# A change to a kernel

A Trainium2 kernel in raw Bass. Each change is traced through the code before it is run; then its result is given, and at the end why.

## The inputs

From the reference program:

~~~python
kernel_name = 'mk_seq_postln_d1_jaxref_r8_6c5482'
~~~

The reference program's inputs, by name, type and shape:

~~~text
L0_attn_x: float32 [32, 256, 128]
L0_attn_W_attn: float32 [384, 128]
L0_attn_W_proj: float32 [128, 128]
L0_attn_lora_attn_A: float32 [128, 64]
L0_attn_lora_attn_B: float32 [64, 384]
L0_attn_lora_proj_A: float32 [128, 64]
L0_attn_lora_proj_B: float32 [64, 128]
L0_attn_bn_gamma: float32 [384]
L0_attn_bn_beta: float32 [384]
L0_ffn_router_ln_scale: float32 [128]
L0_ffn_router_ln_bias: float32 [128]
L0_ffn_router_w: float32 [8, 128]
L0_ffn_router_b: float32 [8]
L0_ffn_expert_ln_scale: float32 [8, 128]
L0_ffn_expert_ln_bias: float32 [8, 128]
L0_ffn_w1: float32 [8, 512, 128]
L0_ffn_b1: float32 [8, 512]
L0_ffn_w2: float32 [8, 128, 512]
L0_ffn_b2: float32 [8, 128]
~~~

## The kernel

This version passes the check below. Parts that the changes do not touch are left out, as marked.

~~~python
from contextlib import ExitStack
import concourse.bass as bass
from concourse import mybir
F32 = mybir.dt.float32
BF16 = mybir.dt.bfloat16
F16 = mybir.dt.float16
I32 = mybir.dt.int32
U32 = mybir.dt.uint32
ALU = mybir.AluOpType
ACT = mybir.ActivationFunctionType
AXX = mybir.AxisListType.X
P = 128
MASKED = -1e30
EPS_BN = 1e-5
EPS_POST = 1e-5
EPS_FFN = 1e-6
class Progress:
    def __init__(self, eng, sem):
        self.eng, self.sem, self.base, self.n = eng, sem, 0, 0
    def did(self, ins):
        ins.then_inc(self.sem, 1)
        self.n += 1
    def settle(self):
        self.eng.wait_ge(self.sem, self.base + self.n)
def wait(eng, sem, value):
    if isinstance(value, int) and value <= 0:
        return
    eng.wait_ge(sem, value)
def run_steps(eng, step, total, unroll, front, back, progress=None, per_step=0):
    loops = (total - front - back) // unroll
    for k in range(front):
        step(k, k % unroll, k // unroll, k)
    if loops:
        start = progress.n if progress else 0
        with eng.Fori(0, loops) as i:
            if progress:
                progress.base = eng.snap(i * (unroll * per_step))
            for j in range(front, front + unroll):
                step(eng.snap(i * unroll + j), j % unroll, eng.snap(i + j // unroll), None)
            if progress:
                assert progress.n - start == unroll * per_step, (progress.n - start, unroll * per_step)
        if progress:
            progress.base, progress.n = 0, start + loops * unroll * per_step
    for k in range(front + loops * unroll, total):
        step(k, k % unroll, k // unroll, k)
def build(nc, x, w_attn, w_proj, la_a, la_b, lp_a, lp_b, gamma, beta, r_ls, r_lb, r_w, r_b,
          e_ls, e_lb, w1, b1, w2, b2, out):
    NB, T, C = x.shape
    E, H, _ = w1.shape
    R = la_a.shape[1]
    HC = H // P
    NTOK = NB * T
    NT = NTOK // P
    TPB = T // P
    CAP = NTOK + P
    DUMMY = E * CAP
    NB0 = 22
    NG = 2 * E
    NTILE = 2 * NT + NG
# ... lines 60 to 62 left out
    queue = nc.dram_tensor("queue", [DUMMY + NG * P, P], F32, kind="Internal").ap()
    yrows = nc.dram_tensor("yrows", [NTILE * P, P], F32, kind="Internal").ap()
    with ExitStack() as ctx:
        def sb(name, shape, dt=F32):
            return ctx.enter_context(nc.sbuf_tensor(name, shape, dt))
        def sem(name):
            return ctx.enter_context(nc.semaphore(name))
        bank = [ctx.enter_context(nc.psum_tensor(f"bank{i}", [P, 512], F32)) for i in range(8)]
        xT = sb("xT", [P, NTOK])
        x_all = sb("x_all", [P, NT, P])
        w1T = sb("w1T", [P, E, H])
        w2T = sb("w2T", [P, E, HC, P])
# ... lines 75 to 81 left out
        def carver(region):
            used = [0]
            def carve(shape):
                n, at = 1, used[0]
                for d in shape[1:]:
                    n *= d
                used[0] += n
                assert used[0] <= region.shape[1]
                names = "abcd"[:len(shape) - 1]
                return region[:, at:at + n].rearrange(f"p ({' '.join(names)}) -> p {' '.join(names)}",
                                                      **dict(zip(names, shape[1:])))
            return carve
        late = carver(xT)
        ident = sb("ident", [P, P])
        ident_b = sb("ident_b", [P, P], BF16)
        mask_b = sb("mask_b", [P, P], BF16)
        before = sb("before", [P, P], F16)
        not_before = sb("not_before", [P, P], F16)
        ones_h = sb("ones_h", [P, P], F16)
        ones = sb("ones", [P, P])
        ones_b = sb("ones_b", [P, P], BF16)
        zeros = sb("zeros", [P, P])
        inv_c = sb("inv_c", [1, P])
# ... lines 105 to 107 left out
        s_const, s_par, s_go = sem("s_const"), sem("s_par"), sem("s_go")
        s_pe, s_dve, s_act, s_pool = sem("s_pe"), sem("s_dve"), sem("s_act"), sem("s_pool")
        CH, RING = 4, 4
        NCH = NT // CH
        xin = sb("xin", [P, RING, CH, 132])
        s_xin = [sem(f"s_xin{i}") for i in range(RING)]
        s_t1, s_cp1 = sem("s_t1"), sem("s_cp1")
        s_ev = [sem("s_ev_act"), sem("s_ev_dve")]
        x_chunks = x.rearrange("b t c -> (b t) c").rearrange("(n j p) c -> n p j c", j=CH, p=P)
        wa = sb("wa", [P, 3, P])
        wp = sb("wp", [P, P])
        aA, aB = sb("aA", [P, R]), sb("aB", [R, 3 * P])
        pA, pB = sb("pA", [P, R]), sb("pB", [R, P])
        gb = sb("gb", [P, 2, 3])
        rls, rlb = sb("rls", [P, 1]), sb("rlb", [P, 1])
        rwT, rb = sb("rwT", [P, E]), sb("rb", [1, E])
        aAT, pAT = sb("aAT", [R, P]), sb("pAT", [R, P])
        wm = sb("wm", [P, 3, P])
        wmT = sb("wmT", [P, 3 * P])
        wn = sb("wn", [P, 3, P])
        cov = sb("cov", [P, P + 1])
        mu_row, nmu_row = sb("mu_row", [1, P]), sb("nmu_row", [1, P])
        scr3 = sb("scr3", [P, 3, P])
        bn = sb("bn", [P, 5, 3])
        s_bnv, s_bnl, s_bnr, s_cv = [sem(n) for n in ("s_bnv", "s_bnl", "s_bnr", "s_cv")]
        wpmT = sb("wpmT", [P, P])
        wp2T = sb("wp2T", [P, P])
        tv_bc = sb("tv_bc", [P, P])
        MT = sb("MT", [P, P])
# ... lines 137 to 141 left out
        rl_bc = sb("rl_bc", [P, P])
        rl_d = sb("rl_d", [P, 1])
        RW = sb("RW", [P, E])
        w_rows = sb("w_rows", [P, 2 * E * H])
        w1n = w_rows[:, 0:E * H].rearrange("p (e k d) -> p e k d", e=E, k=HC)
        w2n = w_rows[:, E * H:2 * E * H].rearrange("p (e h) -> p e h", e=E)
        after_weights = carver(w_rows)
        b1r = sb("b1r", [E * HC, P])
        b1c = sb("b1c", [P, E * HC])
        ls_bc, ld_bc = sb("ls_bc", [P, E * P]), sb("ld_bc", [P, E * P])
        w1s = sb("w1s", [P, HC, P])
        w1k = sb("w1k", [P, HC])
        s_w = [sem("s_w0"), sem("s_w1")]
        s_b1, s_b1t, s_b1c, s_ls, s_ld, s_w1p, s_wt, s_wc = [sem(n) for n in (
            "s_b1", "s_b1t", "s_b1c", "s_ls", "s_ld", "s_w1p", "s_wt", "s_wc")]
        U = 4
# ... lines 158 to 205 left out
        XR = 4
# ... lines 207 to 227 left out
        N_PARAM = 12
        s_own_dve, s_own_pool = sem("s_own_dve"), sem("s_own_pool")
        def own_wait(eng, s_own):
            eng.sem_inc(s_own, 1)
        out_v = out.rearrange("b (j p) c -> b p j c", p=P)
        s_x1, s_b2 = sem("s_x1"), sem("s_b2")
        zero_col = sb("zero_col", [P, 1])
        def x_row(b, t):
            return x_all[:, bass.ds(b * TPB + t, 1), :].rearrange("p a c -> p (a c)")
        block = ctx.enter_context(nc.Block())
        @block.sync
        def _(sp):
            def load_chunk(c, slot):
                sp.dma_start(xin[:, slot, :, 0:P], x_chunks[c]).then_inc(s_xin[slot], 16)
            def load_expert(e, slot, use):
                wait(sp, s_w[slot], use * 32)
                sp.dma_start(w1n[:, bass.ds(e, 1)].rearrange("p a k d -> p (a k) d"),
                             w1[e].rearrange("(k p) d -> p k d", p=P)).then_inc(s_w[slot], 16)
                sp.dma_start(w2n[:, bass.ds(e, 1)].rearrange("p a h -> p (a h)"), w2[e]).then_inc(s_w[slot], 16)
            for c in range(RING):
                load_chunk(c, c)
            sp.dma_start(b1r[:], b1.rearrange("e (k p) -> (e k) p", p=P)).then_inc(s_b1, 16)
            sp.dma_start(ls_bc[:], e_ls.rearrange("e d -> (e d)").partition_broadcast(P)).then_inc(s_ls, 16)
            sp.dma_start(ld_bc[:], e_lb.rearrange("e d -> (e d)").partition_broadcast(P)).then_inc(s_ls, 16)
            for e in range(2):
                load_expert(e, e, 0)
            with nc.allow_non_contiguous_dma(reason="small parameters, transposed"):
                for dst, src in ((wa[:], w_attn.rearrange("(i a) c -> i a c", a=3)), (wp[:], w_proj),
                                 (aA[:], la_a), (aB[:], la_b), (pA[:], lp_a), (pB[:], lp_b),
                                 (gb[:, 0, :], gamma.rearrange("(a p) -> p a", p=P)),
                                 (gb[:, 1, :], beta.rearrange("(a p) -> p a", p=P)),
                                 (rls[:], r_ls.unsqueeze(1)), (rlb[:], r_lb.unsqueeze(1)),
                                 (rb[:], r_b.unsqueeze(0)), (rwT[:], r_w.rearrange("e d -> d e"))):
                    sp.dma_start(dst, src).then_inc(s_par, 16)
            sp.dma_start(b2_bc[:], b2.rearrange("e d -> (e d)").partition_broadcast(P)).then_inc(s_go, 16)
            with sp.Fori(1, NCH // RING) as i:
                for j in range(RING):
                    sp.wait_ge(s_t1, i * RING + (j - RING + 1))
                    sp.wait_ge(s_cp1, i * RING + (j - RING + 1))
                    load_chunk(i * RING + j, j)
                    if j < 2:
                        load_expert(sp.snap(i * 2 + j), j, i)
            wait(sp, s_const, 1)
            sp.dma_start(queue[DUMMY:DUMMY + NG * P, :].rearrange("(a p) c -> p a c", p=P),
                         zeros[:, :].unsqueeze(1).to_broadcast([P, NG, P])).then_inc(s_zero, 16)
            sp.wait_ge(s_pad, 1)
            for e in range(E):
                end = sp.value_load(ends_i[0:1, e:e + 1], min_val=e * CAP, max_val=e * CAP + NTOK)
                sp.dma_start(queue[bass.ds(end, P), :], zeros[:]).then_inc(s_padd, 16)
            for q in range(U):
                sp.wait_ge(s_scat[q], 16 * 2 * TPB * (NB // U))
            sp.wait_ge(s_padd, 16 * E)
            sp.wait_ge(s_zero, 16)
            sp.wait_ge(s_tab, 1)
            def load_rows(j, slot):
                wait(sp, s_gt, j - XR + 1)
                row = sp.value_load(tab_row[0:1, bass.ds(j, 1)], min_val=0, max_val=DUMMY + (NG - 1) * P)
                sp.dma_start(xg[:, slot], queue[bass.ds(row, P), :]).then_inc(s_xg[slot], 16)
            run_steps(sp, lambda k, slot, use, known: load_rows(k, slot), NTILE, XR, XR, 0)
            with sp.Fori(0, NB) as b:
                sp.wait_ge(s_os, b + 1)
                sp.dma_start(out_v[b], x_all[:, bass.ds(b * TPB, TPB), :]).then_inc(s_out, 16)
            sp.wait_ge(s_out, 16 * NB)
        @block.gpsimd
        def _(pool):
# ... lines 293 to 345 left out
            pool.sem_inc(s_b2, 1)
            def scatter_step(b, q, use, known):
                wait(pool, s_pos, b + 1)
                own_wait(pool, s_own_pool)
                for t in range(TPB):
                    for c in range(2):
                        pool.indirect_dma_start(
                            out=queue, out_offset=bass.IndirectOffsetOnAxis(pos_i[:, q, t, c:c + 1], 0),
                            in_=xh[:, q, t, :], in_offset=None).then_inc(s_scat[q], 16)
            run_steps(pool, scatter_step, NB, U, 0, 0)
            def gather_step(b, r, n_tiles):
                wait(pool, s_comb, b - U + 1)
                pool.tensor_copy(yidx[:, r], ypos[:, bass.ds(b * TPB, TPB), :]).then_inc(s_yi, 1)
                wait(pool, s_yi, b + 1)
                own_wait(pool, s_own_pool)
                for t in range(TPB):
                    for c in range(2):
                        pool.indirect_dma_start(
                            out=gy[:, r, t, c, :], out_offset=None, in_=yrows[0:n_tiles * P, :],
                            in_offset=bass.IndirectOffsetOnAxis(yidx[:, r, t, c:c + 1], 0)).then_inc(s_gy[r], 16)
# ... lines 366 to 372 left out
        s_fold_pe, s_fold_dve = sem("s_fold_pe"), sem("s_fold_dve")
        @block.tensor
        def _(pe):
            mm, tr = pe.matmul, pe.transpose
            pe.wait_ge(s_const, 1)
            gram = bank[7][:, 0:P + 1]
            def gram_zero(start):
                return mm(gram, zeros[:], xin[:, 0, 0, 0:P + 1], start=start, stop=not start)
            pe.wait_ge(s_xin[0], 16)
            gram_zero(True)
            def chunk_step(k, q, use, known):
                pe.wait_ge(s_xin[q], use * 16 + 16)
                wait(pe, s_ev[q % 2], use * 2 + q // 2)
                for t in range(CH):
                    tr(bank[q % 2][:, t * P:(t + 1) * P], xin[:, q, t, 0:P], ident[:])
                for t in range(CH):
                    last = mm(gram, xin[:, q, t, 0:P], xin[:, q, t, 0:P + 1], start=False, stop=False)
                last.then_inc(s_t1, 1)
                if known == 0:
                    pe.wait_ge(s_b1, 16)
                    tr(bank[6][:, 0:E * HC], b1r[:], ident[0:E * HC, 0:E * HC]).then_inc(s_b1t, 1)
            run_steps(pe, chunk_step, NCH, RING, RING, 0)
            gram_zero(False)
            groups = iter(range(2 * E))
            def transpose_weights(n):
                for g in [next(groups) for _ in range(n)]:
                    e, which = g // 2, g % 2
                    if which == 0:
                        pe.wait_ge(s_w1p, e + 1)
                        pe.wait_ge(s_w[e % 2], 32 * (e // 2 + 1))
                    wait(pe, s_wc, g - 2)
                    for h in range(HC):
                        last = tr(bank[4 + g % 3][:, h * P:(h + 1) * P],
                                  w1n[:, e, h, :] if which == 0 else w2n[:, e, h * P:(h + 1) * P], ident[:])
                    last.then_inc(s_wt, 1)
            def round_opens(r):
                wait(pe, s_fold_dve, r)
            pe.wait_ge(s_par, 16 * N_PARAM)
            for h in range(2):
                pe.wait_ge(s_ev[h], NCH // 2)
            tr(bank[0][0:R, 0:P], aA[:], ident[:])
            tr(bank[0][0:R, P:2 * P], pA[:], ident[:]).then_inc(s_fold_pe, 1)
            transpose_weights(1)
            round_opens(1)
            mm(bank[1][:, 0:3 * P], aAT[:], aB[:], start=True, stop=True)
            mm(bank[2][:, 0:P], wp[:], ident[:], start=True, stop=False)
            mm(bank[2][:, 0:P], pB[:], pAT[:], start=False, stop=True)
            mm(bank[3][0:1, 0:P], cov[:, P:P + 1], ident[:], start=True, stop=True).then_inc(s_fold_pe, 1)
            transpose_weights(2)
            round_opens(2)
            for a in range(3):
                tr(bank[0][:, a * P:(a + 1) * P], wm[:, a, :], ident[:])
            mm(bank[3][:, P:2 * P], nmu_row[:], mu_row[:], start=True, stop=True)
            mm(bank[2][:, P:2 * P], wp[:], wpmT[:], start=True, stop=True).then_inc(s_fold_pe, 1)
            transpose_weights(1)
            round_opens(3)
            for g in range(3):
                tr(bank[0][:, g * P:(g + 1) * P], wmT[:, g * P:(g + 1) * P], ident[:])
            for g in range(3):
                last = mm(bank[1][:, g * (P + 1):(g + 1) * (P + 1)], wmT[:, g * P:(g + 1) * P], cov[:],
                          start=True, stop=True)
            last.then_inc(s_fold_pe, 1)
            transpose_weights(8)
            round_opens(4)
            mm(bank[2][:, 0:P], wn[:, 0, :], wn[:, 1, :], start=True, stop=True)
            mm(bank[2][:, P:P + 1], wn[:, 1, :], bn[:, 2, 0:1], start=True, stop=True)
            mm(bank[3][:, 0:P], wn[:, 2, :], wp2T[:], start=True, stop=True)
            mm(bank[3][:, P:2 * P], tv_bc[:], wp2T[:], start=True, stop=True)
            mm(bank[3][:, 2 * P:2 * P + E], rl_bc[:], rwT[:], start=True, stop=False)
            mm(bank[3][:, 2 * P:2 * P + E], inv_c[:], rb[:], start=False, stop=True).then_inc(s_fold_pe, 1)
            transpose_weights(4)
            round_opens(5)
            pe.wait_ge(s_wc, 2 * E)
            tally = bank[7][:, 0:TPB * E]
            logits = bank[5][:, T:T + TPB * E]
            def add(t, weights, m, **kw):
                return mm(bank[7][:, t * E:(t + 1) * E], weights[:], m, skip_group_check=True, **kw)
            mm(tally, ones_h[:], base_h[:].rearrange("p t e -> p (t e)"), start=True, stop=False,
               skip_group_check=True)
            def rank_rest(s):
                for t in range(TPB):
                    add(t, not_before, m_sum[:, s, t, :], start=False, stop=False)
                return add(0, ones_h, m_sum[:, s, 1, :], start=False, stop=False)
            def z_and_v(b, s, q):
                pe.wait_ge(s_xts, b + 1)
                wait(pe, s_zs, b)
                mm(bank[0][:, 0:T], MT[:], xTs[:, s, :], start=True, stop=True).then_inc(s_z, 1)
                if isinstance(b, int) and b == 0:
                    pe.wait_ge(s_cv, 1)
                wait(pe, s_vs, b)
                for t in range(TPB):
                    o = bank[1][:, t * P:(t + 1) * P]
                    mm(o, ones_b[:], cv3[:], start=True, stop=False)
                    last = mm(o, xTs[:, s, t * P:(t + 1) * P], wvvT[:], start=False, stop=True)
                last.then_inc(s_v, 1)
            def scores(b, s):
                pe.wait_ge(s_zs, b + 1)
                wait(pe, s_p, b - 1)
                sc = bank[2 + s]
                mm(sc[:, 0:P], ident_b[:], mask_b[:], start=True, stop=False)
                mm(sc[:, 0:P], zT[:, s, 0:P], xTs[:, s, 0:P], start=False, stop=True)
                mm(sc[:, P:2 * P], zT[:, s, P:T], xTs[:, s, 0:P], start=True, stop=True)
                mm(sc[:, 2 * P:3 * P], ident_b[:], mask_b[:], start=True, stop=False)
                mm(sc[:, 2 * P:3 * P], zT[:, s, P:T], xTs[:, s, P:T], start=False, stop=True).then_inc(s_sc, 1)
            def attend_step(k, q, use, known):
                has = {d: known is None or 0 <= known - d < NB for d in (-1, 1, 3, 4)}
# ... lines 479 to 481 left out
                if has[1]:
# ... lines 483 to 539 left out
            def ffn_step(k, q, use, known):
                if known is None or known >= 2:
                    e = pe.value_load(tab_e[0:1, bass.ds(k - 2, 1)], min_val=0, max_val=E - 1)
                if known is None or known < NTILE:
                    pe.wait_ge(s_xg[q], use * 16 + 16)
                    wait(pe, s_gts, k - 1)
                    tr(bank[q % 2][:, 0:P], xg[:, q, :], ident[:]).then_inc(s_gt, 1)
                if known is None or 0 <= known - 1 < NTILE:
                    j, s = k - 1, (q - 1) % 2
# ... lines 549 to 568 left out
        def _(act):
            def cp(out_, in_, bias=0.0):
                return act.activation(out_, in_, ACT.Identity, bias=bias)
            act.preload_act_table_set("natural_log_exp_and_others")
            act.wait_ge(s_const, 1)
            with act.Fori(0, NCH // 2) as i:
                act.wait_ge(s_t1, i * 2 + 1)
                cp(xT[:, bass.ds(i * (2 * CH * P), CH * P)], bank[0][:]).then_inc(s_ev[0], 1)
            for g in range(2 * E):
                act.wait_ge(s_wt, g + 1)
                dst = w2T[:, g // 2].rearrange("p h d -> p (h d)") if g % 2 else w1T[:, g // 2, :]
                cp(dst, bank[4 + g % 3][:], bias=zero_col[:]).then_inc(s_wc, 1)
                if g == 3:
                    act.wait_ge(s_bnv, 1)
                    act.activation(bn[:, 3, :], bn[:, 0, :], ACT.Ln, bias=eps_bn[:]).then_inc(s_bnl, 1)
                    act.wait_ge(s_bnl, 1)
                    act.activation(bn[:, 1, :], bn[:, 3, :], ACT.Exp, scale=-0.5).then_inc(s_bnr, 1)
            for h in range(2):
                act.wait_ge(s_ev[h], NCH // 2)
            act.wait_ge(s_fold_dve, 5)
            def copy_xT(b, s):
                wait(act, s_sc, b - 1)
                cp(xTs[:, s, :], xT[:, bass.ds(b * T, T)]).then_inc(s_xts, 1)
            def copy_z_v(b, q):
                act.wait_ge(s_z, b + 1)
                wait(act, s_sc, b - 1)
                cp(zT[:, q % 2, :], bank[0][:, 0:T], bias=u_z[:]).then_inc(s_zs, 1)
                act.wait_ge(s_v, b + 1)
                wait(act, s_y, b - U + 1)
                cp(vs[:, q % U].rearrange("p t c -> p (t c)"), bank[1][:, 0:T]).then_inc(s_vs, 1)
            def attend_step(k, q, use, known):
                has = {d: known is None or 0 <= known - d < NB for d in (-2, -1, 0, 1, 2, 3)}
                if known == 0:
# ... lines 602 to 604 left out
                if has[0]:
# ... lines 606 to 611 left out
                    act.activation(pr[:, s, 1:3, :].rearrange("p t c -> p (t c)"), bank[2 + s][:, P:3 * P], ACT.Exp,
                                   bias=nmax[:, s, 1:2], accum_out=rsum[:, q % U, 1:2]).then_inc(s_p, 1)
                if has[1]:
                    b, s = k - 1, (q - 1) % 2
                    act.wait_ge(s_pt, b + 1)
                    wait(act, s_y, b - 1)
                    cp(prT[:, s].rearrange("p t c -> p (t c)"), bank[4][:, 0:3 * P]).then_inc(s_pts, 1)
                if has[-1]:
                    copy_z_v(k + 1, q + 1)
                if has[3]:
                    b, s = k - 3, (q - 3) % 2
                    act.wait_ge(s_xht, b + 1)
                    wait(act, s_lg, b - 1)
                    cp(xhT[:, s].rearrange("p t c -> p (t c)"), bank[6][:, 0:T], bias=one_col[:]).then_inc(s_xhts, 1)
                if has[-2]:
                    copy_xT(k + 2, q % 2)
# ... lines 628 to 639 left out
            run_steps(act, attend_step, NB + 3, U, 5, 3)
            act.wait_ge(s_gd, 1)
            act.activation(gates[:, :, 1], gd[:], ACT.Exp).then_inc(s_ge, 1)
            def ffn_step(k, q, use, known):
                if known is None or known < NTILE:
                    act.wait_ge(s_gt, k + 1)
                    wait(act, s_h, k - 1)
                    cp(xgT[:, q % 2, :], bank[q % 2][:, 0:P], bias=one_col[:]).then_inc(s_gts, 1)
                if known is None or known >= 3:
                    j, slot = k - 3, (q - 3) % XR
                    act.wait_ge(s_yy, j + 1)
                    wait(act, s_yo[slot], (use if q == 3 else use - 1) * 16)
                    cp(ysb[:, slot, :], bank[4 + (q - 3) % 2][:, 0:P], bias=zero_col[:]).then_inc(s_ys, 1)
                if known is None or 0 <= known - 1 < NTILE:
                    j, s = k - 1, (q - 1) % 2
# ... lines 655 to 662 left out
            act.preload_act_table_set("natural_log_exp_and_others")
            def rsqrt_act(out_, ln_, neg_var, done):
                act.activation(ln_, neg_var, ACT.Ln, bias=eps_col[:], scale=-1.0).then_inc(s_ln7, 1)
                act.wait_ge(s_ln7, done + 1)
                act.activation(out_, ln_, ACT.Exp, scale=-0.5).then_inc(s_r7, 1)
            def norm(b, t, scale, shift):
                return act.activation(x_row(b, t), x_row(b, t), ACT.Identity, bias=shift, scale=scale)
# ... lines 670 to 672 left out
            with act.Fori(0, NB0) as b:
# ... lines 674 to 676 left out
                last.then_inc(s_os, 1)
            def norm_step(n, s, use, known):
                b = n + NB0
                mine = neg_mv[:, bass.ds(b * TPB, TPB), :]
# ... lines 681 to 693 left out
        def _(v):
            pg = Progress(v, s_dve)
            def op(ins):
                pg.did(ins)
            v.wait_ge(s_const, 1)
            def copy_chunk(c):
                v.wait_ge(s_t1, c * 2 + 2)
                v.tensor_copy(xT[:, bass.ds(c * (2 * CH * P) + CH * P, CH * P)], bank[1][:]).then_inc(s_ev[1], 1)
            def fold_expert(e, q, use):
                def of_expert(bc):
                    return bc[:, bass.ds(e * P, P)].unsqueeze(1).to_broadcast([P, HC, P])
                w = w1n[:, bass.ds(e, 1)].rearrange("p a k d -> p (a k) d")
                v.wait_ge(s_w[q], use * 32 + 32)
                op(v.tensor_tensor(w1s[:], w, of_expert(ld_bc), ALU.mult))
                op(v.tensor_tensor(w, w, of_expert(ls_bc), ALU.mult))
                pg.settle()
                op(v.tensor_reduce(w1k[:], w1s[:], AXX, ALU.add))
                pg.settle()
                op(v.scalar_tensor_tensor(out=w1k[:], in0=w1k[:], scalar=1.0 / C, in1=b1c[:, bass.ds(e * HC, HC)],
                                          op0=ALU.mult, op1=ALU.add))
                pg.settle()
                v.tensor_tensor(w, w, w1k[:].unsqueeze(2).to_broadcast([P, HC, P]), ALU.add).then_inc(s_w1p, 1)
            def chunk_and_expert(c, q, use, known):
                copy_chunk(c)
                if known == 0:
                    v.wait_ge(s_b1t, 1)
                    v.tensor_scalar(b1c[:], bank[6][:, 0:E * HC], 1.0 / C, None, ALU.mult).then_inc(s_b1c, 1)
                    v.wait_ge(s_ls, 32)
                    v.tensor_tensor(ld_bc[:], ld_bc[:], ls_bc[:], ALU.subtract).then_inc(s_ld, 1)
                    v.wait_ge(s_b1c, 1)
                    v.wait_ge(s_ld, 1)
                else:
                    fold_expert(c - 1, (q - 1) % 2, use if q == 1 else use - 1)
            run_steps(v, chunk_and_expert, NCH // 2, 2, 2, 0, progress=pg, per_step=4)
            fold_expert(E - 1, 1, E // 2 - 1)
            v.wait_ge(s_fold_pe, 1)
            v.wait_ge(s_par, 16 * N_PARAM)
            op(v.tensor_copy(aAT[:], bank[0][0:R, 0:P]))
            op(v.tensor_copy(pAT[:], bank[0][0:R, P:2 * P]))
# ... lines 733 to 735 left out
            v.wait_ge(s_fold_pe, 2)
            op(v.tensor_tensor(wm[:].rearrange("p a c -> p (a c)"), bank[1][:, 0:3 * P],
                               wa[:].rearrange("p a c -> p (a c)"), ALU.add))
            op(v.tensor_copy(wpmT[:], bank[2][:, 0:P]))
            op(v.tensor_copy(mu_row[:], bank[3][0:1, 0:P]))
            op(v.tensor_scalar(nmu_row[:], bank[3][0:1, 0:P], -1.0, None, ALU.mult))
            pg.settle()
            v.sem_inc(s_fold_dve, 1)
            v.wait_ge(s_fold_pe, 3)
            op(v.tensor_copy(wmT[:].rearrange("c (i a) -> c a i", a=3),
                             bank[0][:, 0:3 * P].rearrange("c (a i) -> c a i", a=3)))
            op(v.tensor_tensor(cov[:, 0:P], bank[3][:, P:2 * P], cov[:, 0:P], ALU.add))
            op(v.tensor_copy(wp2T[:], bank[2][:, P:2 * P]))
            pg.settle()
            v.sem_inc(s_fold_dve, 1)
            v.wait_ge(s_fold_pe, 4)
            pj = bank[1][:, 0:3 * (P + 1)].rearrange("p (g c) -> p g c", g=3)
            op(v.tensor_copy(wn[:].rearrange("p a c -> p (a c)"), bank[0][:, 0:3 * P]))
            op(v.tensor_tensor(rl_d[:], rlb[:], rls[:], ALU.subtract))
            pg.settle()
            for g in range(3):
                op(v.tensor_tensor(scr3[:, g, :], pj[:, g, 0:P], wn[:, g, :], ALU.mult))
            op(v.tensor_scalar(rl_bc[:], ones[:], rl_d[:], 1.0 / C, ALU.mult, ALU.mult))
            pg.settle()
            op(v.tensor_reduce(bn[:, 0, :], scr3[:], AXX, ALU.add))
            pg.settle()
# ... lines 762 to 773 left out
            op(v.tensor_tensor(bn[:, 3, :], pj[:, :, P], bn[:, 1, :], ALU.mult))
# ... lines 775 to 784 left out
            v.wait_ge(s_fold_pe, 5)
# ... lines 786 to 800 left out
            v.sem_inc(s_cv, 1)
            v.wait_ge(s_cp1, NCH)
            lgb = bank[5][:, T:T + TPB * E].rearrange("p (t e) -> p t e", e=E)
            rkb = bank[7][:, 0:TPB * E].rearrange("p (t e) -> p t e", e=E)
            def attend_step(k, q, use, known):
                has = {d: known is None or 0 <= known - d < NB for d in (0, 1, 2, 3, 4, 5)}
                if known == NB + 1:
# ... lines 808 to 813 left out
                def one_hots(b):
                    return oh_all[:, bass.ds(b * TPB, TPB), :, :]
# ... lines 816 to 878 left out
            PER_STEP = 1 + 2 + 1 + 2 + 2 + 1 + 1 + 2 + 1
# ... lines 880 to 943 left out
            AHEAD = 2
            def fetch_w1(k, q):
                e = v.value_load(tab_e[0:1, bass.ds(k, 1)], min_val=0, max_val=E - 1)
                wait(v, s_h, k - XR + 1)
                v.tensor_copy(w1c[:, q % XR, :], w1T[:, bass.ds(e, 1), :].rearrange("p a h -> p (a h)")
                              ).then_inc(s_w1s, 1)
            for k in range(AHEAD):
                fetch_w1(k, k)
            def ffn_step(k, q, use, known):
                fetch_w1(k + AHEAD, q + AHEAD)
                if known in (1, 2, 3):
                    late_routing(known - 1)
                if known == 3:
                    v.sem_inc(s_ypos, 1)
# ... lines 958 to 973 left out
            def moments_half(b, half):
                for t in range(TPB):
                    if half == 0:
                        op(v.bn_stats(st7[:, t, :], x_row(b, t)))
                    else:
                        op(v.bn_aggr(mv7[:, t, :], st7[:, t, :]))
            def store_moments(b):
                v.tensor_scalar(neg_mv[:, bass.ds(b * TPB, TPB), :], mv7[:], -1.0, None, ALU.mult).then_inc(s_mv, 1)
            v.wait_ge(s_x1, NB)
            def both_step(m, q, use, known):
                if known is None or known + K0 + AHEAD < NTILE:
                    fetch_w1(m + K0 + AHEAD, q + K0 + AHEAD)
                combine_half(use * U + q // 2, q // 2, use, q % 2, known is None or known >= 2,
                             known is None or known >= 4)
            BOTH = 2 * NB0
            run_steps(v, both_step, BOTH, 2 * U, 4 + (BOTH - 4 - 4) % (2 * U), 4, progress=pg, per_step=4)
            def tail_step(n, q, use, known):
                b, r = n + NB0, (q + NB0) % U
                b_use = use + NB0 // U + (q + NB0 % U) // U
                for half in range(2):
                    combine_half(b, r, b_use, half)
                if known == 1:
                    v.wait_ge(s_r7, 1)
                    v.tensor_tensor(sh70[:], neg_mv[:, 0:NB0 * TPB, 0], r70[:], ALU.mult).then_inc(s_sh70, 1)
            NB1 = NB - NB0
            TAIL_FRONT = U + NB1 % U
# ... lines 1000 to 1007 left out
NAMES = ("x", "W_attn", "W_proj", "lora_attn_A", "lora_attn_B", "lora_proj_A", "lora_proj_B", "bn_gamma", "bn_beta")
FFN_NAMES = ("router_ln_scale", "router_ln_bias", "router_w", "router_b", "expert_ln_scale", "expert_ln_bias",
             "w1", "b1", "w2", "b2")
def kernel(**inputs):
# ... lines 1012 to 1016 left out
    for name in ["L0_attn_" + n for n in NAMES] + ["L0_ffn_" + n for n in FFN_NAMES]:
        a = np.ascontiguousarray(inputs[name])
        arrays[name] = a
        args.append(nc.dram_tensor(name, a.shape, mybir.dt.from_np(a.dtype), kind="ExternalInput").ap())
    shape = inputs["L0_attn_x"].shape
    out = nc.dram_tensor("out", shape, F32, kind="ExternalOutput").ap()
# ... lines 1023 to 1026 left out
~~~

## The check

Each version is built for the chip and then run in the instruction-level simulator with its race detector on. The run must end, and the outputs must be finite and agree with the reference within bounds. A version can fail by a data race, a semaphore race, a deadlock, NaN or inf, wrong values, a read of memory that it has not written, or a refusal by the build. The simulator fills memory that was never written with NaN and refuses most reads of bytes that still belong to an earlier tile.

## Change 1, to the kernel above

~~~diff
--- before.py
+++ after.py
@@ -112,7 +112,7 @@
         xin = sb("xin", [P, RING, CH, 132])
         s_xin = [sem(f"s_xin{i}") for i in range(RING)]
         s_t1, s_cp1 = sem("s_t1"), sem("s_cp1")
-        s_ev = [sem("s_ev_act"), sem("s_ev_dve")]
+        s_ev = sem("s_ev")
         x_chunks = x.rearrange("b t c -> (b t) c").rearrange("(n j p) c -> n p j c", j=CH, p=P)
         wa = sb("wa", [P, 3, P])
         wp = sb("wp", [P, P])
@@ -126,7 +126,6 @@
         wmT = sb("wmT", [P, 3 * P])
         wn = sb("wn", [P, 3, P])
         cov = sb("cov", [P, P + 1])
-        mu_row, nmu_row = sb("mu_row", [1, P]), sb("nmu_row", [1, P])
         scr3 = sb("scr3", [P, 3, P])
         bn = sb("bn", [P, 5, 3])
         s_bnv, s_bnl, s_bnr, s_cv = [sem(n) for n in ("s_bnv", "s_bnl", "s_bnr", "s_cv")]
@@ -143,9 +142,13 @@
         rl_d = sb("rl_d", [P, 1])
         RW = sb("RW", [P, E])
         w_rows = sb("w_rows", [P, 2 * E * H])
-        w1n = w_rows[:, 0:E * H].rearrange("p (e k d) -> p e k d", e=E, k=HC)
-        w2n = w_rows[:, E * H:2 * E * H].rearrange("p (e h) -> p e h", e=E)
-        after_weights = carver(w_rows)
+        w2n = w_rows[:, 0:E * H].rearrange("p (e h) -> p e h", e=E)
+        w1n = w_rows[:, E * H:2 * E * H].rearrange("p (e k d) -> p e k d", e=E, k=HC)
+        LATE_W = 3
+        EARLY = 2 * E - LATE_W
+        after_weights = carver(w_rows[:, 0:(2 * E - LATE_W) * H])
+        def weights_bank(g):
+            return bank[4 + g % 3 if g < EARLY else 6]
         b1r = sb("b1r", [E * HC, P])
         b1c = sb("b1c", [P, E * HC])
         ls_bc, ld_bc = sb("ls_bc", [P, E * P]), sb("ld_bc", [P, E * P])
@@ -246,19 +249,8 @@
                 sp.dma_start(w2n[:, bass.ds(e, 1)].rearrange("p a h -> p (a h)"), w2[e]).then_inc(s_w[slot], 16)
             for c in range(RING):
                 load_chunk(c, c)
-            sp.dma_start(b1r[:], b1.rearrange("e (k p) -> (e k) p", p=P)).then_inc(s_b1, 16)
-            sp.dma_start(ls_bc[:], e_ls.rearrange("e d -> (e d)").partition_broadcast(P)).then_inc(s_ls, 16)
-            sp.dma_start(ld_bc[:], e_lb.rearrange("e d -> (e d)").partition_broadcast(P)).then_inc(s_ls, 16)
             for e in range(2):
                 load_expert(e, e, 0)
-            with nc.allow_non_contiguous_dma(reason="small parameters, transposed"):
-                for dst, src in ((wa[:], w_attn.rearrange("(i a) c -> i a c", a=3)), (wp[:], w_proj),
-                                 (aA[:], la_a), (aB[:], la_b), (pA[:], lp_a), (pB[:], lp_b),
-                                 (gb[:, 0, :], gamma.rearrange("(a p) -> p a", p=P)),
-                                 (gb[:, 1, :], beta.rearrange("(a p) -> p a", p=P)),
-                                 (rls[:], r_ls.unsqueeze(1)), (rlb[:], r_lb.unsqueeze(1)),
-                                 (rb[:], r_b.unsqueeze(0)), (rwT[:], r_w.rearrange("e d -> d e"))):
-                    sp.dma_start(dst, src).then_inc(s_par, 16)
             sp.dma_start(b2_bc[:], b2.rearrange("e d -> (e d)").partition_broadcast(P)).then_inc(s_go, 16)
             with sp.Fori(1, NCH // RING) as i:
                 for j in range(RING):
@@ -370,6 +362,7 @@
                     pool.wait_ge(s_ypos, 1)
                 run_steps(pool, lambda n, q, use, known: gather_step(n + first, (q + first) % U, n_tiles),
                           last - first, U, U if first == 0 else 0, 0)
+        s_gram = sem("s_gram")
         s_fold_pe, s_fold_dve = sem("s_fold_pe"), sem("s_fold_dve")
         @block.tensor
         def _(pe):
@@ -380,9 +373,41 @@
                 return mm(gram, zeros[:], xin[:, 0, 0, 0:P + 1], start=start, stop=not start)
             pe.wait_ge(s_xin[0], 16)
             gram_zero(True)
+            def round_opens(r):
+                wait(pe, s_fold_dve, r)
+            def fold_round(r):
+                round_opens(r)
+                if r == 0:
+                    pe.wait_ge(s_par, 16 * N_PARAM)
+                    tr(bank[5][0:R, 0:P], aA[:], ident[:])
+                    last = tr(bank[5][0:R, P:2 * P], pA[:], ident[:])
+                elif r == 1:
+                    mm(bank[3][:, 0:3 * P], aAT[:], aB[:], start=True, stop=True)
+                    mm(bank[2][:, 0:P], wp[:], ident[:], start=True, stop=False)
+                    last = mm(bank[2][:, 0:P], pB[:], pAT[:], start=False, stop=True)
+                elif r == 2:
+                    for a in range(3):
+                        tr(bank[4][:, a * P:(a + 1) * P], wm[:, a, :], ident[:])
+                    last = mm(bank[2][:, P:2 * P], wp[:], wpmT[:], start=True, stop=True)
+                elif r == 3:
+                    for g in range(3):
+                        last = tr(bank[5][:, g * P:(g + 1) * P], wmT[:, g * P:(g + 1) * P], ident[:])
+                elif r == 4:
+                    for g in range(3):
+                        last = mm(bank[3][:, g * (P + 1):(g + 1) * (P + 1)], wmT[:, g * P:(g + 1) * P], cov[:],
+                                  start=True, stop=True)
+                else:
+                    mm(bank[2][:, 0:P], wn[:, 0, :], wn[:, 1, :], start=True, stop=True)
+                    mm(bank[2][:, P:P + 1], wn[:, 1, :], bn[:, 2, 0:1], start=True, stop=True)
+                    mm(bank[3][:, 0:P], wn[:, 2, :], wp2T[:], start=True, stop=True)
+                    mm(bank[3][:, P:2 * P], tv_bc[:], wp2T[:], start=True, stop=True)
+                    mm(bank[3][:, 2 * P:2 * P + E], rl_bc[:], rwT[:], start=True, stop=False)
+                    last = mm(bank[3][:, 2 * P:2 * P + E], inv_c[:], rb[:], start=False, stop=True)
+                last.then_inc(s_fold_pe, 1)
+            ROUND_AFTER_CHUNK = {1: 0, 4: 1, 6: 2, 7: 3}
             def chunk_step(k, q, use, known):
                 pe.wait_ge(s_xin[q], use * 16 + 16)
-                wait(pe, s_ev[q % 2], use * 2 + q // 2)
+                wait(pe, s_ev, k - 1)
                 for t in range(CH):
                     tr(bank[q % 2][:, t * P:(t + 1) * P], xin[:, q, t, 0:P], ident[:])
                 for t in range(CH):
@@ -391,58 +416,29 @@
                 if known == 0:
                     pe.wait_ge(s_b1, 16)
                     tr(bank[6][:, 0:E * HC], b1r[:], ident[0:E * HC, 0:E * HC]).then_inc(s_b1t, 1)
-            run_steps(pe, chunk_step, NCH, RING, RING, 0)
-            gram_zero(False)
-            groups = iter(range(2 * E))
-            def transpose_weights(n):
-                for g in [next(groups) for _ in range(n)]:
-                    e, which = g // 2, g % 2
-                    if which == 0:
-                        pe.wait_ge(s_w1p, e + 1)
-                        pe.wait_ge(s_w[e % 2], 32 * (e // 2 + 1))
-                    wait(pe, s_wc, g - 2)
+                if known in ROUND_AFTER_CHUNK:
+                    fold_round(ROUND_AFTER_CHUNK[known])
+            run_steps(pe, chunk_step, NCH, RING, 2 * RING, 0)
+            gram_zero(False).then_inc(s_gram, 1)
+            def transpose_weights(first, last):
+                for g in range(first, last):
+                    pe.wait_ge(s_w[g % 2], 32 * (g % E // 2 + 1))
+                    if g >= E:
+                        pe.wait_ge(s_w1p, g - E + 1)
+                    wait(pe, s_wc, g - 2 if g <= EARLY else g)
                     for h in range(HC):
-                        last = tr(bank[4 + g % 3][:, h * P:(h + 1) * P],
-                                  w1n[:, e, h, :] if which == 0 else w2n[:, e, h * P:(h + 1) * P], ident[:])
-                    last.then_inc(s_wt, 1)
-            def round_opens(r):
-                wait(pe, s_fold_dve, r)
-            pe.wait_ge(s_par, 16 * N_PARAM)
-            for h in range(2):
-                pe.wait_ge(s_ev[h], NCH // 2)
-            tr(bank[0][0:R, 0:P], aA[:], ident[:])
-            tr(bank[0][0:R, P:2 * P], pA[:], ident[:]).then_inc(s_fold_pe, 1)
-            transpose_weights(1)
-            round_opens(1)
-            mm(bank[1][:, 0:3 * P], aAT[:], aB[:], start=True, stop=True)
-            mm(bank[2][:, 0:P], wp[:], ident[:], start=True, stop=False)
-            mm(bank[2][:, 0:P], pB[:], pAT[:], start=False, stop=True)
-            mm(bank[3][0:1, 0:P], cov[:, P:P + 1], ident[:], start=True, stop=True).then_inc(s_fold_pe, 1)
-            transpose_weights(2)
-            round_opens(2)
-            for a in range(3):
-                tr(bank[0][:, a * P:(a + 1) * P], wm[:, a, :], ident[:])
-            mm(bank[3][:, P:2 * P], nmu_row[:], mu_row[:], start=True, stop=True)
-            mm(bank[2][:, P:2 * P], wp[:], wpmT[:], start=True, stop=True).then_inc(s_fold_pe, 1)
-            transpose_weights(1)
-            round_opens(3)
-            for g in range(3):
-                tr(bank[0][:, g * P:(g + 1) * P], wmT[:, g * P:(g + 1) * P], ident[:])
-            for g in range(3):
-                last = mm(bank[1][:, g * (P + 1):(g + 1) * (P + 1)], wmT[:, g * P:(g + 1) * P], cov[:],
-                          start=True, stop=True)
-            last.then_inc(s_fold_pe, 1)
-            transpose_weights(8)
-            round_opens(4)
-            mm(bank[2][:, 0:P], wn[:, 0, :], wn[:, 1, :], start=True, stop=True)
-            mm(bank[2][:, P:P + 1], wn[:, 1, :], bn[:, 2, 0:1], start=True, stop=True)
-            mm(bank[3][:, 0:P], wn[:, 2, :], wp2T[:], start=True, stop=True)
-            mm(bank[3][:, P:2 * P], tv_bc[:], wp2T[:], start=True, stop=True)
-            mm(bank[3][:, 2 * P:2 * P + E], rl_bc[:], rwT[:], start=True, stop=False)
-            mm(bank[3][:, 2 * P:2 * P + E], inv_c[:], rb[:], start=False, stop=True).then_inc(s_fold_pe, 1)
-            transpose_weights(4)
-            round_opens(5)
-            pe.wait_ge(s_wc, 2 * E)
+                        done = tr(weights_bank(g)[:, h * P:(h + 1) * P],
+                                  w2n[:, g, h * P:(h + 1) * P] if g < E else w1n[:, g - E, h, :], ident[:])
+                    done.then_inc(s_wt, 1)
+            pe.wait_ge(s_fold_dve, 4)
+            transpose_weights(0, 1)
+            fold_round(4)
+            transpose_weights(1, 7)
+            fold_round(5)
+            transpose_weights(7, EARLY)
+            pe.wait_ge(s_ev, NCH)
+            pe.wait_ge(s_wc, EARLY)
+            round_opens(6)
             tally = bank[7][:, 0:TPB * E]
             logits = bank[5][:, T:T + TPB * E]
             def add(t, weights, m, **kw):
@@ -479,6 +475,10 @@
                 if known == 0:
                     z_and_v(0, 0, 0)
                     scores(0, 0)
+                if known is not None and known < LATE_W:
+                    transpose_weights(EARLY + known, EARLY + known + 1)
+                if known == LATE_W:
+                    pe.wait_ge(s_wc, 2 * E)
                 if has[1]:
                     b, s = k - 1, (q - 1) % 2
                     pe.wait_ge(s_p, b + 1)
@@ -569,23 +569,35 @@
         def _(act):
             def cp(out_, in_, bias=0.0):
                 return act.activation(out_, in_, ACT.Identity, bias=bias)
+            act.dma_start(b1r[:], b1.rearrange("e (k p) -> (e k) p", p=P)).then_inc(s_b1, 16)
+            act.dma_start(ls_bc[:], e_ls.rearrange("e d -> (e d)").partition_broadcast(P)).then_inc(s_ls, 16)
+            act.dma_start(ld_bc[:], e_lb.rearrange("e d -> (e d)").partition_broadcast(P)).then_inc(s_ls, 16)
+            with nc.allow_non_contiguous_dma(reason="small parameters, transposed"):
+                for dst, src in ((wa[:], w_attn.rearrange("(i a) c -> i a c", a=3)), (wp[:], w_proj),
+                                 (aA[:], la_a), (aB[:], la_b), (pA[:], lp_a), (pB[:], lp_b),
+                                 (gb[:, 0, :], gamma.rearrange("(a p) -> p a", p=P)),
+                                 (gb[:, 1, :], beta.rearrange("(a p) -> p a", p=P)),
+                                 (rls[:], r_ls.unsqueeze(1)), (rlb[:], r_lb.unsqueeze(1)),
+                                 (rb[:], r_b.unsqueeze(0)), (rwT[:], r_w.rearrange("e d -> d e"))):
+                    act.dma_start(dst, src).then_inc(s_par, 16)
             act.preload_act_table_set("natural_log_exp_and_others")
             act.wait_ge(s_const, 1)
-            with act.Fori(0, NCH // 2) as i:
-                act.wait_ge(s_t1, i * 2 + 1)
-                cp(xT[:, bass.ds(i * (2 * CH * P), CH * P)], bank[0][:]).then_inc(s_ev[0], 1)
-            for g in range(2 * E):
+            def copy_chunk(c, q, use, known):
+                act.wait_ge(s_t1, c + 1)
+                cp(xT[:, bass.ds(c * (CH * P), CH * P)], bank[q][:]).then_inc(s_ev, 1)
+            run_steps(act, copy_chunk, NCH, 2, 0, 0)
+            def copy_weights(g):
                 act.wait_ge(s_wt, g + 1)
-                dst = w2T[:, g // 2].rearrange("p h d -> p (h d)") if g % 2 else w1T[:, g // 2, :]
-                cp(dst, bank[4 + g % 3][:], bias=zero_col[:]).then_inc(s_wc, 1)
-                if g == 3:
+                dst = w2T[:, g].rearrange("p h d -> p (h d)") if g < E else w1T[:, g - E, :]
+                cp(dst, weights_bank(g)[:], bias=zero_col[:]).then_inc(s_wc, 1)
+            for g in range(EARLY):
+                copy_weights(g)
+                if g == 2:
                     act.wait_ge(s_bnv, 1)
                     act.activation(bn[:, 3, :], bn[:, 0, :], ACT.Ln, bias=eps_bn[:]).then_inc(s_bnl, 1)
                     act.wait_ge(s_bnl, 1)
                     act.activation(bn[:, 1, :], bn[:, 3, :], ACT.Exp, scale=-0.5).then_inc(s_bnr, 1)
-            for h in range(2):
-                act.wait_ge(s_ev[h], NCH // 2)
-            act.wait_ge(s_fold_dve, 5)
+            act.wait_ge(s_fold_dve, 6)
             def copy_xT(b, s):
                 wait(act, s_sc, b - 1)
                 cp(xTs[:, s, :], xT[:, bass.ds(b * T, T)]).then_inc(s_xts, 1)
@@ -637,6 +649,8 @@
                     act.wait_ge(s_ln, b + 1)
                     act.activation(rr_all[:, bass.ds(b, 1), :, :].rearrange("p a n t -> p (a n) t"), lnv[:, s], ACT.Exp,
                                    scale=-0.5).then_inc(s_rr, 1)
+                if known is not None and known < LATE_W:
+                    copy_weights(EARLY + known)
             run_steps(act, attend_step, NB + 3, U, 5, 3)
             act.wait_ge(s_gd, 1)
             act.activation(gates[:, :, 1], gd[:], ACT.Exp).then_inc(s_ge, 1)
@@ -696,9 +710,6 @@
             def op(ins):
                 pg.did(ins)
             v.wait_ge(s_const, 1)
-            def copy_chunk(c):
-                v.wait_ge(s_t1, c * 2 + 2)
-                v.tensor_copy(xT[:, bass.ds(c * (2 * CH * P) + CH * P, CH * P)], bank[1][:]).then_inc(s_ev[1], 1)
             def fold_expert(e, q, use):
                 def of_expert(bc):
                     return bc[:, bass.ds(e * P, P)].unsqueeze(1).to_broadcast([P, HC, P])
@@ -713,51 +724,50 @@
                                           op0=ALU.mult, op1=ALU.add))
                 pg.settle()
                 v.tensor_tensor(w, w, w1k[:].unsqueeze(2).to_broadcast([P, HC, P]), ALU.add).then_inc(s_w1p, 1)
-            def chunk_and_expert(c, q, use, known):
-                copy_chunk(c)
-                if known == 0:
-                    v.wait_ge(s_b1t, 1)
-                    v.tensor_scalar(b1c[:], bank[6][:, 0:E * HC], 1.0 / C, None, ALU.mult).then_inc(s_b1c, 1)
-                    v.wait_ge(s_ls, 32)
-                    v.tensor_tensor(ld_bc[:], ld_bc[:], ls_bc[:], ALU.subtract).then_inc(s_ld, 1)
-                    v.wait_ge(s_b1c, 1)
-                    v.wait_ge(s_ld, 1)
+            def fold_round(r):
+                v.wait_ge(s_fold_pe, r + 1)
+                if r == 0:
+                    op(v.tensor_copy(aAT[:], bank[5][0:R, 0:P]))
+                    op(v.tensor_copy(pAT[:], bank[5][0:R, P:2 * P]))
+                elif r == 1:
+                    op(v.tensor_tensor(wm[:].rearrange("p a c -> p (a c)"), bank[3][:, 0:3 * P],
+                                       wa[:].rearrange("p a c -> p (a c)"), ALU.add))
+                    op(v.tensor_copy(wpmT[:], bank[2][:, 0:P]))
+                elif r == 2:
+                    op(v.tensor_copy(wmT[:].rearrange("c (i a) -> c a i", a=3),
+                                     bank[4][:, 0:3 * P].rearrange("c (a i) -> c a i", a=3)))
+                    op(v.tensor_copy(wp2T[:], bank[2][:, P:2 * P]))
                 else:
-                    fold_expert(c - 1, (q - 1) % 2, use if q == 1 else use - 1)
-            run_steps(v, chunk_and_expert, NCH // 2, 2, 2, 0, progress=pg, per_step=4)
-            fold_expert(E - 1, 1, E // 2 - 1)
-            v.wait_ge(s_fold_pe, 1)
-            v.wait_ge(s_par, 16 * N_PARAM)
-            op(v.tensor_copy(aAT[:], bank[0][0:R, 0:P]))
-            op(v.tensor_copy(pAT[:], bank[0][0:R, P:2 * P]))
+                    op(v.tensor_copy(wn[:].rearrange("p a c -> p (a c)"), bank[5][:, 0:3 * P]))
+                    op(v.tensor_tensor(rl_d[:], rlb[:], rls[:], ALU.subtract))
+                    pg.settle()
+                    op(v.tensor_scalar(rl_bc[:], ones[:], rl_d[:], 1.0 / C, ALU.mult, ALU.mult))
+                pg.settle()
+                v.sem_inc(s_fold_dve, 1)
+            v.wait_ge(s_b1t, 1)
+            op(v.tensor_scalar(b1c[:], bank[6][:, 0:E * HC], 1.0 / C, None, ALU.mult))
+            v.wait_ge(s_ls, 32)
+            op(v.tensor_tensor(ld_bc[:], ld_bc[:], ls_bc[:], ALU.subtract))
+            pg.settle()
+            def expert_step(e, q, use, known):
+                if known is not None:
+                    fold_round(known)
+                fold_expert(e, q, use)
+            run_steps(v, expert_step, E, 2, 4, 0, progress=pg, per_step=4)
+            v.wait_ge(s_gram, 1)
             op(v.tensor_scalar(cov[:], bank[7][:, 0:P + 1], 1.0 / NTOK, None, ALU.mult))
             pg.settle()
             v.sem_inc(s_fold_dve, 1)
-            v.wait_ge(s_fold_pe, 2)
-            op(v.tensor_tensor(wm[:].rearrange("p a c -> p (a c)"), bank[1][:, 0:3 * P],
-                               wa[:].rearrange("p a c -> p (a c)"), ALU.add))
-            op(v.tensor_copy(wpmT[:], bank[2][:, 0:P]))
-            op(v.tensor_copy(mu_row[:], bank[3][0:1, 0:P]))
-            op(v.tensor_scalar(nmu_row[:], bank[3][0:1, 0:P], -1.0, None, ALU.mult))
-            pg.settle()
-            v.sem_inc(s_fold_dve, 1)
-            v.wait_ge(s_fold_pe, 3)
-            op(v.tensor_copy(wmT[:].rearrange("c (i a) -> c a i", a=3),
-                             bank[0][:, 0:3 * P].rearrange("c (a i) -> c a i", a=3)))
-            op(v.tensor_tensor(cov[:, 0:P], bank[3][:, P:2 * P], cov[:, 0:P], ALU.add))
-            op(v.tensor_copy(wp2T[:], bank[2][:, P:2 * P]))
-            pg.settle()
-            v.sem_inc(s_fold_dve, 1)
-            v.wait_ge(s_fold_pe, 4)
-            pj = bank[1][:, 0:3 * (P + 1)].rearrange("p (g c) -> p g c", g=3)
-            op(v.tensor_copy(wn[:].rearrange("p a c -> p (a c)"), bank[0][:, 0:3 * P]))
-            op(v.tensor_tensor(rl_d[:], rlb[:], rls[:], ALU.subtract))
-            pg.settle()
+            v.wait_ge(s_fold_pe, 5)
+            pj = bank[3][:, 0:3 * (P + 1)].rearrange("p (g c) -> p g c", g=3)
             for g in range(3):
                 op(v.tensor_tensor(scr3[:, g, :], pj[:, g, 0:P], wn[:, g, :], ALU.mult))
-            op(v.tensor_scalar(rl_bc[:], ones[:], rl_d[:], 1.0 / C, ALU.mult, ALU.mult))
+            op(v.tensor_copy(bn[:, 2, :], pj[:, :, P]))
             pg.settle()
             op(v.tensor_reduce(bn[:, 0, :], scr3[:], AXX, ALU.add))
+            op(v.tensor_tensor(bn[:, 4, :], bn[:, 2, :], bn[:, 2, :], ALU.mult))
+            pg.settle()
+            op(v.tensor_tensor(bn[:, 0, :], bn[:, 0, :], bn[:, 4, :], ALU.subtract))
             pg.settle()
             v.sem_inc(s_bnv, 1)
             op(v.tensor_scalar(bn[:, 4, :], bn[:, 0, :], -0.5, -0.5 * EPS_BN, ALU.mult, ALU.add))
@@ -771,7 +781,7 @@
             pg.settle()
             op(v.tensor_tensor(bn[:, 1, :], bn[:, 1, :], gb[:, 0, :], ALU.mult))
             pg.settle()
-            op(v.tensor_tensor(bn[:, 3, :], pj[:, :, P], bn[:, 1, :], ALU.mult))
+            op(v.tensor_tensor(bn[:, 3, :], bn[:, 2, :], bn[:, 1, :], ALU.mult))
             pg.settle()
             op(v.tensor_tensor(bn[:, 2, :], gb[:, 1, :], bn[:, 3, :], ALU.subtract))
             pg.settle()
@@ -782,7 +792,7 @@
             op(v.tensor_scalar(tv_bc[:], ones[:], bn[:, 2, 2:3], None, ALU.mult))
             pg.settle()
             v.sem_inc(s_fold_dve, 1)
-            v.wait_ge(s_fold_pe, 5)
+            v.wait_ge(s_fold_pe, 6)
             op(v.tensor_copy(MT[:], bank[2][:, 0:P]))
             op(v.tensor_copy(u_z[:], bank[2][:, P:P + 1]))
             op(v.tensor_copy(wvvT[:], bank[3][:, 0:P]))
~~~

### Trace

1. Hunks in order.
   - `s_ev` becomes one semaphore.
   - `mu_row` and `nmu_row` go.
   - `w_rows` is swapped: w2n first, then w1n. `LATE_W = 3`, `EARLY = 2 * E - LATE_W`, `after_weights` shrinks, and `weights_bank` is new.
   - SP loses the b1, ls, ld and parameter DMAs.
   - `s_gram` is new.
   - PE gets `fold_round` 0 to 5 on banks 2, 3, 4, 5, with rounds 0 to 3 after chunks 1, 4, 6, 7. `transpose_weights(first, last)` is rewritten, and three late groups go into `attend_step`.
   - ACT takes the parameter DMAs, all chunk copies and `copy_weights`, and waits on `s_fold_dve` for 6.
   - DVE loses its chunk copies. It gets `fold_round` 0 to 3 inside `expert_step`, cov after `s_gram`, the variance as a raw moment minus a squared mean, and a wait on `s_fold_pe` for 6.

2. Sizes. The old `transpose_weights` calls sum to 1+2+1+8+4 = 16 = 2E, so E = 8. The old DVE ran NCH//2 steps, folded expert c-1 in each but the first, then folded E-1, so NCH = 16. Hence EARLY = 13. HC*P fills a 512-column bank, so H = 512.

3. Chunk evacuation. Can chunk k overwrite bank k%2 before chunk k-2 is copied? PE does `wait(pe, s_ev, k - 1)`. For k=2 that is 1, for k=9 it is 8, for k=15 it is 14. ACT alone increments `s_ev`, once per chunk in order, so count k-1 covers chunk k-2. In the PE loop `(16 - 8) // 4` = 2 trips with j = 8..11, so use is i+2 and the xin wait is 48, then 64. Closed.

4. Do rounds 0 to 3 hang? DVE needs `s_b1t` (chunk 0), then round 0 needs `s_fold_pe` at 1, which PE gives after chunk 1 once `s_par` reaches 192. Those DMAs stand first on ACT, ahead of its waits. PE round 1 needs `s_fold_dve` at 1, given before expert 0 is folded. Rounds 2 and 3 repeat the pattern. Chunk 4 is loaded by SP once `s_t1` and `s_cp1` reach 1, and neither waits on a fold. No cycle there.

5. Banks in rounds 0 to 3. Bank 5 is written in rounds 0 and 3; PE round 3 opens at 3, after DVE has settled round 0. Bank 2 is rewritten in round 2 after DVE read it in round 1. Bank 7 holds gram alone, and no start flag in banks 2 to 5 reaches it, since the Trainium skill's page on PSUM confines the clear to one 2 KiB bank. Before group 0 enters bank 4, `pe.wait_ge(s_fold_dve, 4)` covers the DVE read of round 2. That closes these banks.

6. Weights. Group g reuses the bank of g-3, and `wait(pe, s_wc, g - 2 ...)` asks for g-2 copies, which includes g-3. Groups 13, 14, 15 use bank 6 and wait for 13, 14, 15. The w1n groups wait on `s_w1p` at g-E+1. The remaining three are w1n experts 5 to 7, in columns 13H to 16H, outside `w_rows[:, 0:(2 * E - LATE_W) * H]`. Lines of `attend_step` are partly left out, so other early users of bank 6 are not judged.

7. Count of `s_fold_dve`. DVE `fold_round(r)` ends, for every r, with `pg.settle()` and `v.sem_inc(s_fold_dve, 1)`. `run_steps(v, expert_step, E, 2, 4, 0, ...)` makes known 0, 1, 2, 3 in the front, so four increments: 1 to 4. Then after `v.wait_ge(s_gram, 1)`, cov is written, settled, and the fifth increment comes. After `tv_bc` comes the sixth. A further one followed in the old code: its visible ones were cov 1, wm 2, wmT 3, tv_bc 4, yet PE and ACT waited for 5. That fifth must lie in the unchanged left-out lines after `MT`, and is now the seventh.

8. Does PE round 4 wait for cov? It does `round_opens(r)`, which is `wait(pe, s_fold_dve, r)`, so 4. Value 4 means only that rounds 0 to 3 are done; cov is value 5. The matmul `mm(bank[3][...], wmT[...], cov[:], ...)` reads all 129 columns of cov.

9. Is there another edge from the cov write to that read? Between `gram_zero(False).then_inc(s_gram, 1)` and round 4 PE has `pe.wait_ge(s_fold_dve, 4)` and `transpose_weights(0, 1)`. Group 0 waits for `s_w[0]` at 32 and for `s_wc` at -2, which `wait` skips. Neither depends on DVE passing `s_gram`. `s_w1p` is first waited on at g = 8. So DVE `op(v.tensor_scalar(cov[:], bank[7][:, 0:P + 1], ...))` and the PE read of cov are unordered. DVE may still be folding experts 4 to 7 when PE gets there. The Trainium skill's overview page says engines run in parallel and meet only through semaphores. This one stays open, as a failure.

10. The same offset further on. PE round 5 opens at 5, the cov increment, but it reads `bn[:, 2, 0:1]`, scaled `wn` and `tv_bc`, which are published by the sixth. Groups 1 to 6 before it need `s_wc` up to 4, hence ACT's block at g == 2 and so `s_bnv`, but the DVE operations after the `s_bnr` result remain unordered. PE `round_opens(6)` and ACT `act.wait_ge(s_fold_dve, 6)` are met by the `tv_bc` increment rather than the final one, so reads of `MT` and `u_z` can also precede their copies out of bank 2.

11. Remaining places. `bn[:, 2, :]` holds W·mean, squared and subtracted from the raw second moment, which is algebraically the variance. `fold_expert` has four `op` calls, matching per_step=4. `b1c` and `ld_bc` are settled before the experts. No remaining printed use of `mu_row` is left.

12. Weighing. The count is short by one from round 4 on, and the cov read is unordered on every schedule. Depending on timing it would also read cov that was never written, so a read of memory that it has not written could be what is reported, but the missing order holds in either case. The forecast is a data race on cov between DVE and PE.

Verdict before the run: it fails with a data race (chance of passing: 7 in 100).

### Result

The version read memory that it had not written, or went out of bounds.

~~~text
RuntimeError: Attempt to read data for sbuf tensor cov (id: 47) accessed memory that's uninitialized
~~~

## Trying a fix

Steps 8 and 9 found this: `cov` (id 47) is the tensor that PE round 4 reads at count 4, before its write. Dropping round 3's increment makes cov 4 and `tv_bc` 5, likely 6 last, mending step 10's waits as well.

~~~diff
--- before.py
+++ after.py
@@ -744,5 +744,6 @@
                     op(v.tensor_scalar(rl_bc[:], ones[:], rl_d[:], 1.0 / C, ALU.mult, ALU.mult))
                 pg.settle()
-                v.sem_inc(s_fold_dve, 1)
+                if r < 3:
+                    v.sem_inc(s_fold_dve, 1)
             v.wait_ge(s_b1t, 1)
             op(v.tensor_scalar(b1c[:], bank[6][:, 0:E * HC], 1.0 / C, None, ALU.mult))
~~~

Counts 1 to 3 still open PE rounds 1 to 3; 4 now includes cov and the settled round 3, and 5 includes `tv_bc`. PE increments `s_gram` before it waits for 4, and the remaining expert folds need nothing later from PE, so no cycle appears. The left-out lines carry the risk: the sixth increment is inferred, and they might overwrite the mean now held in `bn[:, 2, :]`. The matching waits outweigh that. Chance of passing: 88 in 100.

The patched version passed the check.

The run confirms that the patched counts end the early read and that a left-out increment supplies the 6, which the try had only inferred; the patched version was not run on a chip. The patch cures the fault. It gives up group 0's overlap with the last expert folds: `pe.wait_ge(s_fold_dve, 4)` now waits for `cov`, though bank 4 needs only round 2's read, which 3 would cover. The round 5 and final waits were not tested alone.

## Why change 1 failed

The rule comes from the code: where a wait on a counting semaphore is the only order between a write and its read, its threshold must count an increment that follows the write. Before the change `cov` was first settled ahead of the first `s_fold_dve` increment, and the matmul that read its last column stood behind `round_opens(1)`. Its update was settled ahead of the third, and the matmuls that read all of it stood behind `round_opens(3)`.

A chip could be harmed too: the overview skill page says engines synchronize only through semaphores, so stale SBUF bytes could enter the fold.

The trace in hindsight. Steps 8 and 9 reached the cause; step 12 chose the wrong outcome: "The forecast is a data race on cov between DVE and PE." It ranked a missing order above an uninitialized read without checking which is met first. In the printed code the only writer of `cov` before the read is the copy from bank 7, and it comes after all eight `fold_expert` calls and `s_gram`. A reader that arrives early finds memory never written, and the check refuses that read.

Step 7's count is borne out: with one increment taken away, PE and ACT still reach 6, while the printed lines supply five. So the failing version had a seventh. Step 10's second fault was real in the code, though not run as a failure of its own; in the patched version the same removed increment mends it.

Step 6 misreads one wait: with `g - 2 if g <= EARLY else g` and EARLY = 13, group 13 itself waits for 11, not 13. The bank is still safe, because `pe.wait_ge(s_wc, EARLY)` has already asked for 13 before `attend_step`.

To carry over. When a rework moves a write behind a new increment of a counting semaphore, recount every later threshold on it; if the early reader precedes the buffer's first write, expect an uninitialized read rather than a race report.
